# A change to a kernel

A Trainium2 kernel in Tile. Each change is traced through the code before it is run; then its result is given, and at the end why.

## The inputs

From the reference program:

~~~python
kernel_name = 'mk_conv_attn_hybrid_d4_conv_nhwc96_6cbbf9'
~~~

The reference program's inputs, by name, type and shape:

~~~text
x: float32 [4, 64, 64, 96]
L0_conv_W_in: float32 [384, 96]
L0_conv_conv_w: float32 [192, 192, 3, 3]
L0_conv_conv_b: float32 [192]
L0_conv_x_proj_w: float32 [38, 192]
L0_conv_dt_proj_w: float32 [192, 6]
L0_conv_dt_proj_b: float32 [192]
L0_conv_A_logs: float32 [192, 16]
L0_conv_Ds: float32 [192]
L0_conv_W_out: float32 [96, 192]
L1_conv_dw_kernel: float32 [3, 3, 1, 96]
L1_conv_dw_bias: float32 [96]
L1_conv_pw_kernel: float32 [1, 1, 96, 96]
L1_conv_pw_bias: float32 [96]
L1_conv_gamma: float32 [96]
L1_conv_beta: float32 [96]
L1_conv_moving_mean: float32 [96]
L1_conv_moving_var: float32 [96]
L2_attn_Wqkv: float32 [96, 288]
L2_attn_bqkv: float32 [288]
L2_attn_Wff: float32 [96, 96]
L2_attn_bff: float32 [96]
L2_ffn_W1: float32 [384, 96]
L2_ffn_b1: float32 [384]
L2_ffn_W2: float32 [96, 384]
L2_ffn_b2: float32 [96]
L3_attn_w1: float32 [192, 96]
L3_attn_bn1_gamma: float32 [192]
L3_attn_bn1_beta: float32 [192]
L3_attn_bn1_mean: float32 [192]
L3_attn_bn1_var: float32 [192]
L3_attn_r: float32 [192, 192]
L3_attn_i: float32 [192, 192]
L3_attn_rb: float32 [192]
L3_attn_ib: float32 [192]
L3_attn_w2: float32 [96, 192]
L3_attn_bn2_gamma: float32 [96]
L3_attn_bn2_beta: float32 [96]
L3_attn_bn2_mean: float32 [96]
L3_attn_bn2_var: float32 [96]
L3_ffn_W1: float32 [384, 96]
L3_ffn_b1: float32 [384]
L3_ffn_W2: float32 [96, 384]
L3_ffn_b2: float32 [96]
~~~

## The kernel

This version passes the check below. Parts that the changes do not touch are left out, as marked.

~~~python
from contextlib import ExitStack
from itertools import chain, islice
import numpy as np
import concourse.bass as bass
import concourse.tile as tile
from concourse import mybir
from concourse._compat import with_exitstack
F32 = mybir.dt.float32
F16 = mybir.dt.float16
F8 = mybir.dt.float8e5
AF = mybir.ActivationFunctionType
ALU = mybir.AluOpType
PSUM = bass.MemoryType.PSUM
DRAM = bass.MemoryType.DRAM
NB = 4
HW = 64
L = HW * HW
C = 96
DI = 192
NS = 16
NG = DI // 8
RK = 6
BLK = 512
NBLK = L // BLK
RPB = BLK // HW
HID = 384
N1 = 64
def conv_taps():
    return [(1, 1)] + [(y, x) for y in range(3) for x in range(3) if (y, x) != (1, 1)]
def tap_window(ky, kx, r0):
    dy, dx = ky - 1, kx - 1
    ra, rb = max(0, -dy - r0), min(RPB, HW - dy - r0)
    ca, cb = max(0, -dx), min(HW, HW - dx)
    return dy, dx, ra, rb, ca, cb
CH = 1024
NCH = L // CH
@with_exitstack
def layer0(ctx: ExitStack, tc: tile.TileContext, a: dict, x1):
    nc = tc.nc
    cp = ctx.enter_context(tc.tile_pool(name="a_const", bufs=1))
    big = ctx.enter_context(tc.tile_pool(name="a_big", bufs=1))
    wk = ctx.enter_context(tc.tile_pool(name="a_work", bufs=1))
    dr = ctx.enter_context(tc.tile_pool(name="a_dram", bufs=1, space=DRAM))
    ps = ctx.enter_context(tc.tile_pool(name="a_psum", bufs=1, space=PSUM))
    def const(name, shape, src):
        t = cp.tile(shape, F32, tag=name, name=name)
        nc.sync.dma_start(t, src)
        return t
    gavg = const("gavg", [C, C], a["gavg"])
    w_in = const("w_in", [C, 2 * DI], a["w_inT"])
    conv_w = const("conv_w", [C, 2, 9, DI], a["convT"])
    conv_b = const("conv_b", [C, 2], a["conv_b"])
    xproj = const("xproj", [C, 2, RK + 2 * NS], a["xprojT"])
    dt_w = const("dt_w", [RK, DI], a["dt_wT"])
    dt_b = const("dt_b", [C, 2], a["dt_b"])
    w_out = const("w_out", [C, 2, C], a["w_outT"])
    red = const("red", [128, 32], a["red"])
    d4 = const("d4", [C, 2], a["ds"])
    nega = const("nega", [128, NG], a["a_logs"])
    nc.vector.tensor_scalar(d4, d4, 4.0, None, ALU.mult)
    nc.scalar.activation(nega, nega, AF.Exp)
    one = cp.tile([C, 2], F32, tag="one", name="one")
    nc.vector.memset(one[:, 0:1], 1.0)
    nc.vector.memset(one[:, 1:2], -1.0)
    nc.vector.tensor_scalar(nega, nega, -1.0, None, ALU.mult)
    def dram(name, shape):
        return [dr.tile(shape, F32, tag=f"{name}{b}", name=f"{name}{b}") for b in range(NB)]
    delta_s = [dram("delta_s", [DI, L]), dram("deltaT_s", [DI, L])]
    du_s = [dram("du_s", [DI, L]), dram("duT_s", [DI, L])]
    bc_s = [dram("bc_s", [2 * NS, L]), dram("bcT_s", [2 * NS, L])]
    y_s = [dram("y_s", [DI, L]), dram("yT_s", [DI, L])]
    y2_s = dram("y2_s", [DI, L])
    ud_s = dram("ud_s", [DI, L])
    sz_s = dram("sz_s", [DI, L])
    def k2(name, shape=(C, BLK)):
        return wk.tile(list(shape), F32, tag="k2", name=name, bufs=8)
    def k10(name):
        return wk.tile([C, RPB + 2, HW], F32, tag="k10", name=name, bufs=2)
    def pre_psum(name, rows=C, cols=BLK):
        t = ps.tile([128, BLK], F32, tag="pre", name=name, bufs=3)
        return t[:rows, :cols]
    def turn(src, dst):
        n = src.shape[0]
        t = wk.tile([C, L], F32, tag="turn", name="turn")
        nc.sync.dma_start(t[:n, :], src)
        for q in range(NCH):
            o = wk.tile([C, CH], F32, tag="turned", name="turned")
            w = CH // HW
            nc.scalar.copy(
                o[:n, :].rearrange("p (w h) -> p w h", h=HW),
                t[:n, :].rearrange("p (h w) -> p w h", w=HW)[:, q * w : (q + 1) * w, :],
            )
            nc.sync.dma_start(dst[:, q * CH : (q + 1) * CH], o[:n, :])
    def natural_exp():
        tc.keep_in_program_order(nc.scalar.preload_act_table_set("natural_log_exp_and_others"))
    def pre(b):
        x = a["xT"][:, b * L : (b + 1) * L]
        stats = wk.tile([C, NBLK, 6], F32, tag="stats", name="stats")
        for i in range(NBLK):
            xs = k2("xs")
            nc.sync.dma_start(xs, x[:, i * BLK : (i + 1) * BLK])
            nc.vector.bn_stats(stats[:, i, :], xs)
        mv = wk.tile([C, 2], F32, tag="mv", name="mv")
        nc.vector.bn_aggr(mv, stats.rearrange("p a b -> p (a b)"))
        gn = wk.tile([C, 4], F32, tag="gn", name="gn", bufs=2)
        pm = pre_psum("pm", C, 1)
        nc.tensor.matmul(pm, lhsT=gavg, rhs=mv[:, 0:1], start=True, stop=True)
        nc.vector.tensor_copy(gn[:, 2:3], pm)
        nc.vector.tensor_tensor(gn[:, 3:4], mv[:, 0:1], gn[:, 2:3], ALU.subtract)
        nc.vector.tensor_tensor(gn[:, 3:4], gn[:, 3:4], gn[:, 3:4], ALU.mult)
        nc.vector.tensor_tensor(gn[:, 3:4], gn[:, 3:4], mv[:, 1:2], ALU.add)
        pv = pre_psum("pv", C, 1)
        nc.tensor.matmul(pv, lhsT=gavg, rhs=gn[:, 3:4], start=True, stop=True)
        nc.vector.tensor_scalar(gn[:, 3:4], pv, 1e-5, None, ALU.add)
        nc.scalar.activation(gn[:, 3:4], gn[:, 3:4], AF.Sqrt)
        nc.vector.reciprocal(gn[:, 0:1], gn[:, 3:4])
        nc.vector.tensor_tensor(gn[:, 1:2], gn[:, 2:3], gn[:, 0:1], ALU.mult)
        nc.vector.tensor_scalar(gn[:, 1:2], gn[:, 1:2], -1.0, None, ALU.mult)
        yield
        for i in range(NBLK):
            r0 = RPB * i
            lo, hi = max(r0 - 1, 0), min(r0 + RPB + 1, HW)
            n = hi - lo
            cols = slice(i * BLK, (i + 1) * BLK)
            xb = k10("xb")
            nc.sync.dma_start(
                xb[:, :n, :], x[:, lo * HW : hi * HW].rearrange("p (r w) -> p r w", w=HW)
            )
            nc.scalar.activation(
                xb[:, :n, :], xb[:, :n, :], AF.Identity, scale=gn[:, 0:1], bias=gn[:, 1:2]
            )
            xp = wk.tile([C, 2, RPB + 2, HW], F32, tag="xp", name="xp")
            for c in range(2):
                for ra, rb in ((0, 5), (5, n)):
                    p = pre_psum("p_xp", C, (rb - ra) * HW)
                    nc.tensor.matmul(
                        p, lhsT=w_in[:, c * C : (c + 1) * C], rhs=xb[:, ra:rb, :],
                        start=True, stop=True,
                    )
                    nc.scalar.copy(xp[:, c, ra:rb, :], p.rearrange("p (r w) -> p r w", w=HW))
            yield
            u = wk.tile([C, 2, BLK], F32, tag="u", name="u", bufs=2)
            for oc in range(2):
                p = pre_psum("p_conv").rearrange("p (r w) -> p r w", w=HW)
                todo = [(t, kc) for t in conv_taps() for kc in range(2)]
                for k, ((ky, kx), kc) in enumerate(todo):
                    dy, dx, ra, rb, ca, cb = tap_window(ky, kx, r0)
                    at = r0 + dy - lo
                    nc.tensor.matmul(
                        p[:, ra:rb, ca:cb],
                        lhsT=conv_w[:, kc, ky * 3 + kx, oc * C : (oc + 1) * C],
                        rhs=xp[:, kc, at + ra : at + rb, ca + dx : cb + dx],
                        start=(k == 0), stop=(k == len(todo) - 1),
                    )
                nc.scalar.activation(
                    u[:, oc, :], p.rearrange("p r w -> p (r w)"), AF.Silu,
                    bias=conv_b[:, oc : oc + 1],
                )
            for c in range(2):
                p = pre_psum("p_z")
                nc.tensor.matmul(
                    p, lhsT=w_in[:, DI + c * C : DI + (c + 1) * C],
                    rhs=xb[:, r0 - lo : r0 - lo + RPB, :], start=True, stop=True,
                )
                sz = k2("sz")
                nc.scalar.activation(sz, p, AF.Silu)
                nc.sync.dma_start(sz_s[b][c * C : (c + 1) * C, cols], sz)
            natural_exp()
            for c in range(2):
                ud = k2("ud")
                nc.scalar.mul(ud, u[:, c, :], d4[:, c : c + 1])
                nc.sync.dma_start(ud_s[b][c * C : (c + 1) * C, cols], ud)
            yield
            px = pre_psum("p_xd", RK + 2 * NS)
            for c in range(2):
                nc.tensor.matmul(
                    px, lhsT=xproj[:, c, :], rhs=u[:, c, :], start=(c == 0), stop=(c == 1)
                )
            xd = k2("xd", (RK + 2 * NS, BLK))
            nc.scalar.copy(xd, px)
            nc.sync.dma_start(bc_s[0][b][:, cols], xd[RK : RK + 2 * NS, :])
            for c in range(2):
                rows = slice(c * C, (c + 1) * C)
                p = pre_psum("p_dt")
                nc.tensor.matmul(p, lhsT=dt_w[:, rows], rhs=xd[:RK, :], start=True, stop=True)
                e = k2("e")
                r = k2("r")
                nc.scalar.activation(e, p, AF.Abs, bias=dt_b[:, c : c + 1])
                nc.scalar.activation(r, p, AF.Relu, bias=dt_b[:, c : c + 1])
                nc.scalar.activation(e, e, AF.Exp, scale=-1.0)
                w = k2("w")
                nc.scalar.activation(w, e, AF.Identity, bias=one[:, 0:1])
                lg = k2("lg")
                nc.scalar.activation(lg, w, AF.Ln)
                nc.scalar.activation(w, w, AF.Identity, bias=one[:, 1:2])
                nc.gpsimd.tensor_tensor(w, w, e, ALU.subtract)
                nc.gpsimd.tensor_tensor(r, r, lg, ALU.add)
                nc.gpsimd.tensor_tensor(r, r, w, ALU.subtract)
                nc.sync.dma_start(delta_s[0][b][rows, cols], r)
                du = k2("du")
                nc.gpsimd.tensor_tensor(du, r, u[:, c, :], ALU.mult)
                nc.sync.dma_start(du_s[0][b][rows, cols], du)
            yield
    def turns(b):
        turn(bc_s[0][b], bc_s[1][b])
        yield
        for c in range(2):
            rows = slice(c * C, (c + 1) * C)
            turn(delta_s[0][b][rows, :], delta_s[1][b][rows, :])
            yield
            turn(du_s[0][b][rows, :], du_s[1][b][rows, :])
            yield
    def turn_back(b):
        for c in range(2):
            rows = slice(c * C, (c + 1) * C)
            turn(y_s[1][b][rows, :], y2_s[b][rows, :])
            yield
    def post(b):
        for i in range(NBLK):
            cols = slice(i * BLK, (i + 1) * BLK)
            p = pre_psum("p_out")
            for c in range(2):
                rows = slice(c * C, (c + 1) * C)
                y, y2, u = k2("y_in"), k2("y2_in"), k2("u_in")
                nc.sync.dma_start(y, y_s[0][b][rows, cols])
                nc.sync.dma_start(y2, y2_s[b][rows, cols])
                nc.sync.dma_start(u, ud_s[b][rows, cols])
                nc.gpsimd.tensor_tensor(y, y, u, ALU.add)
                sz = k2("sz_in")
                nc.sync.dma_start(sz, sz_s[b][rows, cols])
                nc.gpsimd.tensor_tensor(y, y, y2, ALU.add)
                nc.gpsimd.tensor_tensor(y, y, sz, ALU.mult)
                nc.tensor.matmul(p, lhsT=w_out[:, c, :], rhs=y, start=(c == 0), stop=(c == 1))
            xr = k2("xr")
            nc.sync.dma_start(xr, a["xT"][:, b * L + i * BLK : b * L + (i + 1) * BLK])
            nc.vector.tensor_tensor(xr, p, xr, ALU.add)
            nc.scalar.activation(xr, xr, AF.Relu)
            nc.sync.dma_start(x1[b][:, cols], xr)
            yield
    def chunk(q):
        return slice(q * CH, (q + 1) * CH)
    def load(b, g, o):
        rows = slice(g * 8, (g + 1) * 8)
        dl, du = [], []
        for q in range(NCH):
            for dst, src, n, tag, bufs in ((dl, delta_s, "dl", "dl", 7), (du, du_s, "B", "B", 8)):
                t = big.tile([128, CH], F32, tag=tag, name=n, bufs=bufs)
                nc.sync.dma_start(
                    t, src[o][b][rows, chunk(q)].unsqueeze(0).broadcast_to([NS, 8, CH])
                )
                dst.append(t)
        return dl, du
    def inputs(du, rep):
        for q in range(NCH):
            nc.gpsimd.tensor_tensor(du[q], du[q], rep[q], ALU.mult)
    def decay(g, dl, q):
        pa = ps.tile([128, CH], F32, tag="pa", name="pa", bufs=2)
        nc.scalar.activation(pa, dl[q], AF.Exp, scale=nega[:, g : g + 1])
        return pa
    def scan(b, g, o, dl, B, rep, beside):
        rows = slice(g * 8, (g + 1) * 8)
        S = []
        for q in range(NCH):
            pa = decay(g, dl, q)
            s = big.tile([128, CH], F32, tag="S", name="S", bufs=6)
            nc.vector.tensor_tensor_scan(
                s, pa, B[q], S[-1][:, CH - 1 : CH] if S else 0.0, ALU.mult, ALU.add
            )
            S.append(s)
        beside()
        last = None
        for q in reversed(range(NCH)):
            if q < NCH - 1:
                pa = decay(g, dl, q)
            nc.vector.tensor_tensor_scan(
                B[q][:, ::-1], pa[:, ::-1], B[q][:, ::-1],
                last[:, 0:1] if last is not None else 0.0, ALU.mult, ALU.add,
            )
            last = B[q]
            nc.vector.tensor_tensor(S[q], S[q], B[q], ALU.add)
            nc.gpsimd.tensor_tensor(S[q], S[q], rep[q], ALU.mult)
            if q % 2 == 1:
                py = ps.tile([128, BLK], F32, tag="py", name="py")
            for k in range(2):
                at = 32 * (2 * (q % 2) + k)
                nc.tensor.matmul(
                    py[at : at + 32, :], lhsT=red, rhs=S[q][:, k * BLK : (k + 1) * BLK],
                    start=True, stop=True,
                )
            if q % 2 == 0:
                ys = wk.tile([128, BLK], F32, tag="ys", name="ys", bufs=2)
                nc.scalar.copy(ys, py)
                for j in range(4):
                    i = 2 * q + j
                    nc.sync.dma_start(
                        y_s[o][b][rows, i * BLK : (i + 1) * BLK], ys[32 * j : 32 * j + 8, :]
                    )
    def replicas(b, o):
        both = []
        for k in range(2):
            both.append([])
            for q in range(NCH):
                t = big.tile([128, CH], F32, tag=f"rep{k}", name=f"rep{k}", bufs=NCH)
                nc.sync.dma_start(
                    t, bc_s[o][b][k * NS : (k + 1) * NS, chunk(q)].unsqueeze(1).broadcast_to([NS, 8, CH])
                )
                both[k].append(t)
        return both
    halves = [(b, o) for b in range(NB) for o in ((0, 1) if b < NB - 1 else (1, 0))]
    phases = [(b, g, o) for b, o in halves for g in range(NG)]
    def beside_half(h):
        b, o = halves[h]
        first = h % 2 == 0
        steps = []
        if h == 0:
            steps.append((turns(0), 5))
        if first and b > 0:
            steps += [(turn_back(b - 1), 2), (post(b - 1), NBLK)]
        if first and b + 1 < NB:
            steps.append((before[b + 1], NBLK + 1 if b == 0 else 1))
        if not first and b + 1 < NB:
            steps.append((before[b + 1], 2 * NBLK if b == 0 else 3 * NBLK))
            steps.append((turns(b + 1), 5))
        if not first and b + 1 == NB:
            steps.append((turn_back(b), 2))
        return steps
    before = [pre(b) for b in range(NB)]
    for _ in before[0]:
        pass
    rep = replicas(*halves[0])
    loaded = load(*phases[0])
    inputs(loaded[1], rep[0])
    for n, (b, g, o) in enumerate(phases):
        if g == 0:
            steps = beside_half(n // NG)
            aside = chain(*(islice(s, k) for s, k in steps))
            n_aside = sum(k for _, k in steps)
            done = 0
        nxt = phases[n + 1] if n + 1 < len(phases) else None
        ahead = []
        def beside():
            nonlocal done
            if nxt is not None:
                ahead.append(replicas(nxt[0], nxt[2]) if g == NG - 1 else rep)
                ahead.append(load(*nxt))
                inputs(ahead[1][1], ahead[0][0])
            while done < min(n_aside, -(-n_aside * (g + 1) // (NG - 3))):
                next(aside)
                done += 1
        scan(b, g, o, *loaded, rep[1], beside)
        if ahead:
            rep, loaded = ahead
    for _ in post(NB - 1):
        pass
@with_exitstack
def layers123(ctx: ExitStack, tc: tile.TileContext, a: dict, x1, out):
    nc = tc.nc
    cp = ctx.enter_context(tc.tile_pool(name="b_const", bufs=1))
    big = ctx.enter_context(tc.tile_pool(name="b_big", bufs=2))
    setup = ExitStack()
    tmp = setup.enter_context(tc.tile_pool(name="b_setup", bufs=4))
    ps = ctx.enter_context(tc.tile_pool(name="b_psum", bufs=6, space=PSUM))
    def psum(name, rows=128, cols=BLK, tag="mm", bufs=6):
        return ps.tile([128, BLK], F32, tag=tag, name=name, bufs=bufs)[:rows, :cols]
    turn = [0]
    def evacuate(dst, src, relu=False):
        turn[0] ^= 1
        if turn[0]:
            nc.scalar.activation(dst, src, AF.Relu if relu else AF.Copy)
        elif relu:
            nc.vector.tensor_scalar(dst, src, 0.0, None, ALU.max)
        else:
            nc.vector.tensor_copy(dst, src)
    def const(name, shape, src):
        t = cp.tile(shape, F32, tag=name, name=name)
        nc.sync.dma_start(t, src)
        return t
    def scratch(name, shape):
        return tmp.tile(shape, F32, tag="w_tmp", name=name)
# ... lines 380 to 384 left out
    def rsqrt(t, eps):
        nc.vector.tensor_scalar(t, t, eps, None, ALU.add)
        nc.scalar.activation(t, t, AF.Sqrt)
        nc.vector.reciprocal(t, t)
# ... lines 389 to 391 left out
    taps = cp.tile([C, 9, C], F32, tag="taps", name="taps")
    for t in range(9):
        nc.vector.tensor_scalar(taps[:, t, :], pw, dw[:, t : t + 1], None, ALU.mult)
    l1s = cp.tile([C, 2], F32, tag="l1s", name="l1s")
# ... lines 396 to 410 left out
    def quantised(name, shape, src):
        t = scratch(name + "_f", shape)
        nc.sync.dma_start(t, src)
        q = cp.tile(shape, F8, tag=name, name=name)
        nc.vector.tensor_copy(q, t, saturate=False)
        return q
    def ffn_weights(n):
        w1 = quantised(f"w1_{n}", [C, HID], a[f"{n}_W1T"])
        w2 = quantised(f"w2_{n}", [128, 3, C], a[f"{n}_W2T"])
        biases = []
        for k, shape in (("b1", [128, 3]), ("b2", [C, 1])):
            q = quantised(f"{k}q_{n}", shape, a[f"{n}_{k}"])
            t = cp.tile(shape, F32, tag=f"{k}_{n}", name=f"{k}_{n}")
            nc.vector.tensor_copy(t, q)
            biases.append(t)
        return w1, w2, *biases
    ffn2 = ffn_weights("L2")
    ffn3 = ffn_weights("L3")
    w1s = cp.tile([C + 1, DI], F32, tag="w1s", name="w1s")
# ... lines 430 to 439 left out
    filt = cp.tile([128, DI], F32, tag="filt", name="filt")
    nc.sync.dma_start(filt[0:N1, :], a["rd"].broadcast_to([N1, DI]))
    nc.sync.dma_start(filt[N1:128, :], a["idg"].broadcast_to([N1, DI]))
    imp = cp.tile([128, DI], F32, tag="imp", name="imp")
# ... lines 444 to 450 left out
    s2 = cp.tile([C, 2], F32, tag="s2", name="s2")
# ... lines 452 to 457 left out
    wk = ctx.enter_context(tc.tile_pool(name="b_work", bufs=2))
    def blk(i):
        return slice(i * BLK, (i + 1) * BLK)
    def b16(name):
        return big.tile([128, L], F32, tag="b16", name=name, bufs=2)
# ... lines 463 to 479 left out
    def layernorm(t, dst):
        xc = dst if dst.dtype == F32 else b16("xc")[:C, :]
        for h in range(2):
            half = range(h * NBLK // 2, (h + 1) * NBLK // 2)
            pv = psum("p_var", 128, 16, tag="acc", bufs=2)
            for i in half:
# ... lines 486 to 488 left out
                sq = wk.tile([C, BLK], F32, tag="sq", name="sq")
# ... lines 490 to 496 left out
            rs = wk.tile([128, 16], F32, tag="rs", name="rs")
# ... lines 498 to 515 left out
    def attention(t):
# ... lines 517 to 519 left out
        for i in range(NBLK):
# ... lines 521 to 524 left out
            lt = wk.tile([128, 4, C + 1], F32, tag="lt", name="lt")
# ... lines 526 to 532 left out
        def small(name, rows, cols=C):
            return wk.tile([rows, cols], F32, tag="at", name=name, bufs=4)
        def product(name, rows, lhsT, rhs):
            p = psum("p_" + name, rows, C)
            nc.tensor.matmul(p, lhsT=lhsT, rhs=rhs, start=True, stop=True)
            return p
# ... lines 539 to 548 left out
        bias = wk.tile([C, 1], F32, tag="at_bias", name="at_bias")
# ... lines 550 to 558 left out
    def feed_forward(t, weights, done=None):
        w1, w2, b1, b2 = weights
        q = wk.tile([C, L], F8, tag="q8", name="q8", bufs=1)
        layernorm(t, q)
        for i in range(NBLK):
            y = wk.tile([128, 3, BLK], F16, tag="y16", name="y16")
# ... lines 565 to 572 left out
            h = wk.tile([128, 3, BLK], F8, tag="h8", name="h8")
# ... lines 574 to 579 left out
            z = wk.tile([C, BLK], F16, tag="z16", name="z16")
# ... lines 581 to 585 left out
    def spectral(t):
# ... lines 587 to 591 left out
        for hc in range(3):
            hs = slice(hc * N1, (hc + 1) * N1)
            hb = big.tile([128, N1, N1], F32, tag="hb", name="hb", bufs=2)
# ... lines 595 to 607 left out
            z = big.tile([128, N1, N1], F32, tag="z", name="z", bufs=3)
# ... lines 609 to 618 left out
        os_ = [
            big.tile([128, N1, C // 2], F32, tag="hb", name=f"o{k}", bufs=2) for k in range(2)
        ]
        for k0 in range(0, N1, 4):
            if k0 % 8 == 0:
                tw = wk.tile([128, 8, 128], F32, tag="tw", name="tw")
# ... lines 625 to 633 left out
            ya = wk.tile([128, 4, 128], F32, tag="ya", name="ya")
            yb = wk.tile([N1, 4, 128], F32, tag="yb", name="yb")
# ... lines 636 to 643 left out
        vs = [big.tile([128, N1 // 2, C], F32, tag="z", name=f"v{k}", bufs=3) for k in range(2)]
# ... lines 645 to 660 left out
        for n0 in range(0, N1, 8):
            tw = wk.tile([128, 8, N1], F32, tag="itw", name="itw")
# ... lines 663 to 670 left out
            o = wk.tile([C, 8, N1], F32, tag="o_bn", name="o_bn")
# ... lines 672 to 675 left out
    for b in range(NB):
        t = big.tile([C, L], F32, tag="t", name="t", bufs=2)
# ... lines 678 to 680 left out
        spectral(t)
        def store(i):
            nc.sync.dma_start(out[:, b * L + i * BLK : b * L + (i + 1) * BLK], t[:, blk(i)])
        feed_forward(t, ffn3, store)
def kernel_body(tc: tile.TileContext, a: dict, out):
    with tc.tile_pool(name="x1", bufs=1, space=DRAM) as dr:
        x1 = [dr.tile([C, L], F32, tag=f"x1_{b}", name=f"x1_{b}") for b in range(NB)]
        layer0(tc, a, x1)
        layers123(tc, a, x1, out)
def host_layout(i):
    f = lambda v: np.ascontiguousarray(v)
    cols = lambda v, n: f(v.reshape(n, -1).T)
# ... lines 693 to 741 left out
    turn = lambda k: np.exp(2j * np.pi * (k % L) / L)
    def pairs(m, axis):
        return f(
            np.concatenate(
                [np.concatenate([m.real, m.imag], axis), np.concatenate([-m.imag, m.real], axis)]
            ).astype(np.float32)
        )
# ... lines 749 to 756 left out
def kernel(**inputs):
# ... lines 758 to 761 left out
    for name, v in host_layout({k: np.asarray(v) for k, v in inputs.items()}).items():
        arrays[f"in_{name}"] = v
        args[name] = nc.dram_tensor(
            f"in_{name}", v.shape, mybir.dt.from_np(v.dtype), kind="ExternalInput"
        ).ap()
    out = nc.dram_tensor("out_0", (C, NB * L), F32, kind="ExternalOutput").ap()
# ... lines 768 to 772 left out
~~~

## The check

Each version is built for the chip and then run in the instruction-level simulator with its race detector on. The run must end, and the outputs must be finite and agree with the reference within bounds. A version can fail by a data race, a semaphore race, a deadlock, NaN or inf, wrong values, a read of memory that it has not written, or a refusal by the build. The simulator fills memory that was never written with NaN and refuses most reads of bytes that still belong to an earlier tile. Tile gives a tile its slot at its first write; tiles of one tag take their slots in the order in which the code first writes them, while other ready work may be reordered; a deadlock over slots is found when the kernel is built. The race detector takes semaphore waits and drains, with what follows from them, as order. Queue order serves between TensorE's matmuls and transposes, except in the row-tile case below; on another engine it does not order a compute instruction's write after an earlier compute instruction's read, whatever the distance. It also counts as data races, when nothing orders them, two engines on one PSUM bank and 32-partition quadrant, reads included; two matmuls from different row tiles of one tiling mode into one bank and quadrant; and two Pool instructions in which different Q7 cores both read or both write the same 16 partitions, the cores being counted from each operand's start partition. A wait on an engine's compute instruction covers its earlier compute instructions. Most reads of SBUF or PSUM bytes last written under another tensor's name are refused, padding included.

## Change 1, to the kernel above

~~~diff
--- before.py
+++ after.py
@@ -1,5 +1,4 @@
 from contextlib import ExitStack
-from itertools import chain, islice
 import numpy as np
 import concourse.bass as bass
 import concourse.tile as tile
@@ -73,283 +72,416 @@
     ud_s = dram("ud_s", [DI, L])
     sz_s = dram("sz_s", [DI, L])
     def k2(name, shape=(C, BLK)):
-        return wk.tile(list(shape), F32, tag="k2", name=name, bufs=8)
+        return wk.tile(list(shape), F32, tag="k2", name=name, bufs=11)
     def k10(name):
         return wk.tile([C, RPB + 2, HW], F32, tag="k10", name=name, bufs=2)
     def pre_psum(name, rows=C, cols=BLK):
         t = ps.tile([128, BLK], F32, tag="pre", name=name, bufs=3)
         return t[:rows, :cols]
+    ordered = [False]
+    def natural_exp():
+        ins = nc.scalar.preload_act_table_set("natural_log_exp_and_others")
+        if not ordered[0]:
+            tc.keep_in_program_order(ins)
     def turn(src, dst):
         n = src.shape[0]
+        yield "short"
         t = wk.tile([C, L], F32, tag="turn", name="turn")
         nc.sync.dma_start(t[:n, :], src)
         for q in range(NCH):
-            o = wk.tile([C, CH], F32, tag="turned", name="turned")
+            yield "short"
+            o = wk.tile([C, CH], F32, tag="turned", name="turned", bufs=2)
             w = CH // HW
             nc.scalar.copy(
                 o[:n, :].rearrange("p (w h) -> p w h", h=HW),
                 t[:n, :].rearrange("p (h w) -> p w h", w=HW)[:, q * w : (q + 1) * w, :],
             )
-            nc.sync.dma_start(dst[:, q * CH : (q + 1) * CH], o[:n, :])
-    def natural_exp():
-        tc.keep_in_program_order(nc.scalar.preload_act_table_set("natural_log_exp_and_others"))
+            nc.scalar.dma_start(dst[:, q * CH : (q + 1) * CH], o[:n, :])
     def pre(b):
         x = a["xT"][:, b * L : (b + 1) * L]
         stats = wk.tile([C, NBLK, 6], F32, tag="stats", name="stats")
-        for i in range(NBLK):
-            xs = k2("xs")
-            nc.sync.dma_start(xs, x[:, i * BLK : (i + 1) * BLK])
-            nc.vector.bn_stats(stats[:, i, :], xs)
+        for i in range(0, NBLK, 2):
+            yield "short"
+            for k in (i, i + 1):
+                xs = k2("xs")
+                nc.sync.dma_start(xs, x[:, k * BLK : (k + 1) * BLK])
+                nc.vector.bn_stats(stats[:, k, :], xs)
+        yield "short"
         mv = wk.tile([C, 2], F32, tag="mv", name="mv")
         nc.vector.bn_aggr(mv, stats.rearrange("p a b -> p (a b)"))
         gn = wk.tile([C, 4], F32, tag="gn", name="gn", bufs=2)
         pm = pre_psum("pm", C, 1)
         nc.tensor.matmul(pm, lhsT=gavg, rhs=mv[:, 0:1], start=True, stop=True)
+        yield "short"
         nc.vector.tensor_copy(gn[:, 2:3], pm)
         nc.vector.tensor_tensor(gn[:, 3:4], mv[:, 0:1], gn[:, 2:3], ALU.subtract)
         nc.vector.tensor_tensor(gn[:, 3:4], gn[:, 3:4], gn[:, 3:4], ALU.mult)
         nc.vector.tensor_tensor(gn[:, 3:4], gn[:, 3:4], mv[:, 1:2], ALU.add)
         pv = pre_psum("pv", C, 1)
         nc.tensor.matmul(pv, lhsT=gavg, rhs=gn[:, 3:4], start=True, stop=True)
+        yield "short"
         nc.vector.tensor_scalar(gn[:, 3:4], pv, 1e-5, None, ALU.add)
+        yield "long"
         nc.scalar.activation(gn[:, 3:4], gn[:, 3:4], AF.Sqrt)
+        natural_exp()
+        yield "short"
         nc.vector.reciprocal(gn[:, 0:1], gn[:, 3:4])
         nc.vector.tensor_tensor(gn[:, 1:2], gn[:, 2:3], gn[:, 0:1], ALU.mult)
         nc.vector.tensor_scalar(gn[:, 1:2], gn[:, 1:2], -1.0, None, ALU.mult)
-        yield
+        def rows_of(i):
+            r0 = RPB * i
+            return r0, max(r0 - 1, 0), min(r0 + RPB + 1, HW)
+        def load_x(i):
+            _, lo, hi = rows_of(i)
+            xb = k10("xb")
+            nc.sync.dma_start(
+                xb[:, : hi - lo, :], x[:, lo * HW : hi * HW].rearrange("p (r w) -> p r w", w=HW)
+            )
+            return xb
+        nxt = load_x(0)
+        late = []
         for i in range(NBLK):
-            r0 = RPB * i
-            lo, hi = max(r0 - 1, 0), min(r0 + RPB + 1, HW)
+            r0, lo, hi = rows_of(i)
             n = hi - lo
             cols = slice(i * BLK, (i + 1) * BLK)
-            xb = k10("xb")
-            nc.sync.dma_start(
-                xb[:, :n, :], x[:, lo * HW : hi * HW].rearrange("p (r w) -> p r w", w=HW)
-            )
+            def store(dst, src):
+                late.append((dst, src))
+            def flush():
+                for dst, src in late:
+                    nc.sync.dma_start(dst, src)
+                late.clear()
+            yield "short"
+            flush()
+            xb = nxt
             nc.scalar.activation(
                 xb[:, :n, :], xb[:, :n, :], AF.Identity, scale=gn[:, 0:1], bias=gn[:, 1:2]
             )
+            if i + 1 < NBLK:
+                nxt = load_x(i + 1)
             xp = wk.tile([C, 2, RPB + 2, HW], F32, tag="xp", name="xp")
-            for c in range(2):
-                for ra, rb in ((0, 5), (5, n)):
+            parts = ((0, 5), (5, n))
+            def project(c):
+                ps_ = []
+                for ra, rb in parts:
                     p = pre_psum("p_xp", C, (rb - ra) * HW)
                     nc.tensor.matmul(
                         p, lhsT=w_in[:, c * C : (c + 1) * C], rhs=xb[:, ra:rb, :],
                         start=True, stop=True,
                     )
+                    ps_.append(p)
+                return ps_
+            def projected(c, ps_):
+                for (ra, rb), p in zip(parts, ps_):
                     nc.scalar.copy(xp[:, c, ra:rb, :], p.rearrange("p (r w) -> p r w", w=HW))
-            yield
+            p0 = project(0)
+            yield "short"
+            projected(0, p0)
+            p1 = project(1)
+            yield "short"
+            projected(1, p1)
             u = wk.tile([C, 2, BLK], F32, tag="u", name="u", bufs=2)
-            for oc in range(2):
-                p = pre_psum("p_conv").rearrange("p (r w) -> p r w", w=HW)
+            def conv(oc):
+                p = pre_psum("p_conv")
+                pr = p.rearrange("p (r w) -> p r w", w=HW)
                 todo = [(t, kc) for t in conv_taps() for kc in range(2)]
                 for k, ((ky, kx), kc) in enumerate(todo):
                     dy, dx, ra, rb, ca, cb = tap_window(ky, kx, r0)
                     at = r0 + dy - lo
                     nc.tensor.matmul(
-                        p[:, ra:rb, ca:cb],
+                        pr[:, ra:rb, ca:cb],
                         lhsT=conv_w[:, kc, ky * 3 + kx, oc * C : (oc + 1) * C],
                         rhs=xp[:, kc, at + ra : at + rb, ca + dx : cb + dx],
                         start=(k == 0), stop=(k == len(todo) - 1),
                     )
-                nc.scalar.activation(
-                    u[:, oc, :], p.rearrange("p r w -> p (r w)"), AF.Silu,
-                    bias=conv_b[:, oc : oc + 1],
-                )
-            for c in range(2):
+                return p
+            def gate(c):
                 p = pre_psum("p_z")
                 nc.tensor.matmul(
                     p, lhsT=w_in[:, DI + c * C : DI + (c + 1) * C],
                     rhs=xb[:, r0 - lo : r0 - lo + RPB, :], start=True, stop=True,
                 )
+                return p
+            pc = [conv(0)]
+            yield "short"
+            pc.append(conv(1))
+            yield "short"
+            pz = [gate(0)]
+            yield "long"
+            nc.scalar.activation(u[:, 0, :], pc[0], AF.Silu, bias=conv_b[:, 0:1])
+            pz.append(gate(1))
+            nc.scalar.activation(u[:, 1, :], pc[1], AF.Silu, bias=conv_b[:, 1:2])
+            for c in range(2):
                 sz = k2("sz")
-                nc.scalar.activation(sz, p, AF.Silu)
-                nc.sync.dma_start(sz_s[b][c * C : (c + 1) * C, cols], sz)
+                nc.scalar.activation(sz, pz[c], AF.Silu)
+                nc.scalar.dma_start(sz_s[b][c * C : (c + 1) * C, cols], sz)
             natural_exp()
+            yield "short"
             for c in range(2):
                 ud = k2("ud")
                 nc.scalar.mul(ud, u[:, c, :], d4[:, c : c + 1])
-                nc.sync.dma_start(ud_s[b][c * C : (c + 1) * C, cols], ud)
-            yield
+                nc.scalar.dma_start(ud_s[b][c * C : (c + 1) * C, cols], ud)
             px = pre_psum("p_xd", RK + 2 * NS)
             for c in range(2):
                 nc.tensor.matmul(
                     px, lhsT=xproj[:, c, :], rhs=u[:, c, :], start=(c == 0), stop=(c == 1)
                 )
+            yield "short"
             xd = k2("xd", (RK + 2 * NS, BLK))
             nc.scalar.copy(xd, px)
-            nc.sync.dma_start(bc_s[0][b][:, cols], xd[RK : RK + 2 * NS, :])
-            for c in range(2):
-                rows = slice(c * C, (c + 1) * C)
+            nc.scalar.dma_start(bc_s[0][b][:, cols], xd[RK : RK + 2 * NS, :])
+            def step(c):
                 p = pre_psum("p_dt")
-                nc.tensor.matmul(p, lhsT=dt_w[:, rows], rhs=xd[:RK, :], start=True, stop=True)
-                e = k2("e")
-                r = k2("r")
+                nc.tensor.matmul(
+                    p, lhsT=dt_w[:, c * C : (c + 1) * C], rhs=xd[:RK, :], start=True, stop=True
+                )
+                return p
+            def exponentials(c, p):
+                e, r = k2("e"), k2("r")
                 nc.scalar.activation(e, p, AF.Abs, bias=dt_b[:, c : c + 1])
                 nc.scalar.activation(r, p, AF.Relu, bias=dt_b[:, c : c + 1])
                 nc.scalar.activation(e, e, AF.Exp, scale=-1.0)
-                w = k2("w")
+                return e, r
+            def logarithms(e):
+                w, lg = k2("w"), k2("lg")
                 nc.scalar.activation(w, e, AF.Identity, bias=one[:, 0:1])
-                lg = k2("lg")
                 nc.scalar.activation(lg, w, AF.Ln)
                 nc.scalar.activation(w, w, AF.Identity, bias=one[:, 1:2])
+                return w, lg
+            def sums(c, e, r, w, lg):
+                rows = slice(c * C, (c + 1) * C)
                 nc.gpsimd.tensor_tensor(w, w, e, ALU.subtract)
                 nc.gpsimd.tensor_tensor(r, r, lg, ALU.add)
+                yield "short"
                 nc.gpsimd.tensor_tensor(r, r, w, ALU.subtract)
-                nc.sync.dma_start(delta_s[0][b][rows, cols], r)
+                store(delta_s[0][b][rows, cols], r)
                 du = k2("du")
                 nc.gpsimd.tensor_tensor(du, r, u[:, c, :], ALU.mult)
-                nc.sync.dma_start(du_s[0][b][rows, cols], du)
-            yield
+                store(du_s[0][b][rows, cols], du)
+            pd = step(0)
+            yield "short"
+            e0, r0_ = exponentials(0, pd)
+            pd = step(1)
+            yield "short"
+            w0, lg0 = logarithms(e0)
+            yield "short"
+            e1, r1 = exponentials(1, pd)
+            for k in sums(0, e0, r0_, w0, lg0):
+                yield k
+                flush()
+                w1, lg1 = logarithms(e1)
+            yield "short"
+            flush()
+            for k in sums(1, e1, r1, w1, lg1):
+                yield k
+        yield "short"
+        flush()
     def turns(b):
-        turn(bc_s[0][b], bc_s[1][b])
-        yield
+        yield from turn(bc_s[0][b], bc_s[1][b])
         for c in range(2):
             rows = slice(c * C, (c + 1) * C)
-            turn(delta_s[0][b][rows, :], delta_s[1][b][rows, :])
-            yield
-            turn(du_s[0][b][rows, :], du_s[1][b][rows, :])
-            yield
+            yield from turn(delta_s[0][b][rows, :], delta_s[1][b][rows, :])
+            yield from turn(du_s[0][b][rows, :], du_s[1][b][rows, :])
     def turn_back(b):
         for c in range(2):
             rows = slice(c * C, (c + 1) * C)
-            turn(y_s[1][b][rows, :], y2_s[b][rows, :])
-            yield
+            yield from turn(y_s[1][b][rows, :], y2_s[b][rows, :])
     def post(b):
+        def load(i, c):
+            rows, cols = slice(c * C, (c + 1) * C), slice(i * BLK, (i + 1) * BLK)
+            ts = []
+            for name, src in (("y_in", y_s[0]), ("u_in", ud_s), ("y2_in", y2_s), ("sz_in", sz_s)):
+                t = k2(name)
+                nc.sync.dma_start(t, src[b][rows, cols])
+                ts.append(t)
+            return ts
+        yield "short"
+        held = load(0, 0)
         for i in range(NBLK):
             cols = slice(i * BLK, (i + 1) * BLK)
             p = pre_psum("p_out")
             for c in range(2):
-                rows = slice(c * C, (c + 1) * C)
-                y, y2, u = k2("y_in"), k2("y2_in"), k2("u_in")
-                nc.sync.dma_start(y, y_s[0][b][rows, cols])
-                nc.sync.dma_start(y2, y2_s[b][rows, cols])
-                nc.sync.dma_start(u, ud_s[b][rows, cols])
+                yield "short"
+                y, u, y2, sz = held
+                if (i, c) != (NBLK - 1, 1):
+                    held = load(i + c, 1 - c)
                 nc.gpsimd.tensor_tensor(y, y, u, ALU.add)
-                sz = k2("sz_in")
-                nc.sync.dma_start(sz, sz_s[b][rows, cols])
                 nc.gpsimd.tensor_tensor(y, y, y2, ALU.add)
+                yield "short"
                 nc.gpsimd.tensor_tensor(y, y, sz, ALU.mult)
                 nc.tensor.matmul(p, lhsT=w_out[:, c, :], rhs=y, start=(c == 0), stop=(c == 1))
             xr = k2("xr")
             nc.sync.dma_start(xr, a["xT"][:, b * L + i * BLK : b * L + (i + 1) * BLK])
+            yield "short"
             nc.vector.tensor_tensor(xr, p, xr, ALU.add)
             nc.scalar.activation(xr, xr, AF.Relu)
-            nc.sync.dma_start(x1[b][:, cols], xr)
-            yield
+            nc.scalar.dma_start(x1[b][:, cols], xr)
     def chunk(q):
         return slice(q * CH, (q + 1) * CH)
-    def load(b, g, o):
-        rows = slice(g * 8, (g + 1) * 8)
-        dl, du = [], []
-        for q in range(NCH):
-            for dst, src, n, tag, bufs in ((dl, delta_s, "dl", "dl", 7), (du, du_s, "B", "B", 8)):
-                t = big.tile([128, CH], F32, tag=tag, name=n, bufs=bufs)
-                nc.sync.dma_start(
-                    t, src[o][b][rows, chunk(q)].unsqueeze(0).broadcast_to([NS, 8, CH])
-                )
-                dst.append(t)
-        return dl, du
-    def inputs(du, rep):
-        for q in range(NCH):
-            nc.gpsimd.tensor_tensor(du[q], du[q], rep[q], ALU.mult)
-    def decay(g, dl, q):
-        pa = ps.tile([128, CH], F32, tag="pa", name="pa", bufs=2)
-        nc.scalar.activation(pa, dl[q], AF.Exp, scale=nega[:, g : g + 1])
-        return pa
-    def scan(b, g, o, dl, B, rep, beside):
-        rows = slice(g * 8, (g + 1) * 8)
-        S = []
-        for q in range(NCH):
-            pa = decay(g, dl, q)
-            s = big.tile([128, CH], F32, tag="S", name="S", bufs=6)
-            nc.vector.tensor_tensor_scan(
-                s, pa, B[q], S[-1][:, CH - 1 : CH] if S else 0.0, ALU.mult, ALU.add
-            )
-            S.append(s)
-        beside()
-        last = None
-        for q in reversed(range(NCH)):
-            if q < NCH - 1:
-                pa = decay(g, dl, q)
-            nc.vector.tensor_tensor_scan(
-                B[q][:, ::-1], pa[:, ::-1], B[q][:, ::-1],
-                last[:, 0:1] if last is not None else 0.0, ALU.mult, ALU.add,
-            )
-            last = B[q]
-            nc.vector.tensor_tensor(S[q], S[q], B[q], ALU.add)
-            nc.gpsimd.tensor_tensor(S[q], S[q], rep[q], ALU.mult)
-            if q % 2 == 1:
-                py = ps.tile([128, BLK], F32, tag="py", name="py")
-            for k in range(2):
-                at = 32 * (2 * (q % 2) + k)
-                nc.tensor.matmul(
-                    py[at : at + 32, :], lhsT=red, rhs=S[q][:, k * BLK : (k + 1) * BLK],
-                    start=True, stop=True,
-                )
-            if q % 2 == 0:
-                ys = wk.tile([128, BLK], F32, tag="ys", name="ys", bufs=2)
-                nc.scalar.copy(ys, py)
-                for j in range(4):
-                    i = 2 * q + j
-                    nc.sync.dma_start(
-                        y_s[o][b][rows, i * BLK : (i + 1) * BLK], ys[32 * j : 32 * j + 8, :]
-                    )
-    def replicas(b, o):
-        both = []
-        for k in range(2):
-            both.append([])
-            for q in range(NCH):
-                t = big.tile([128, CH], F32, tag=f"rep{k}", name=f"rep{k}", bufs=NCH)
-                nc.sync.dma_start(
-                    t, bc_s[o][b][k * NS : (k + 1) * NS, chunk(q)].unsqueeze(1).broadcast_to([NS, 8, CH])
-                )
-                both[k].append(t)
-        return both
     halves = [(b, o) for b in range(NB) for o in ((0, 1) if b < NB - 1 else (1, 0))]
     phases = [(b, g, o) for b, o in halves for g in range(NG)]
-    def beside_half(h):
+    N = len(phases)
+    dls, Bs, Ss, reps, pys = {}, {}, {}, {}, {}
+    def load_delta(n, q):
+        if n < N:
+            b, g, o = phases[n]
+            t = dls[n, q] = big.tile([128, CH], F32, tag="dl", name="dl", bufs=6)
+            nc.sync.dma_start(
+                t, delta_s[o][b][g * 8 : g * 8 + 8, chunk(q)].unsqueeze(0).broadcast_to([NS, 8, CH])
+            )
+    def load_du(n, q):
+        if n < N:
+            b, g, o = phases[n]
+            t = Bs[n, q] = big.tile([128, CH], F32, tag="B", name="B", bufs=8)
+            nc.sync.dma_start(
+                t, du_s[o][b][g * 8 : g * 8 + 8, chunk(q)].unsqueeze(0).broadcast_to([NS, 8, CH])
+            )
+    def load_rep(h, k, q):
+        if h < len(halves):
+            b, o = halves[h]
+            t = reps[h, k, q] = big.tile([128, CH], F32, tag=f"rep{k}", name=f"rep{k}", bufs=NCH)
+            nc.sync.dma_start(
+                t,
+                bc_s[o][b][k * NS : (k + 1) * NS, chunk(q)].unsqueeze(1).broadcast_to([NS, 8, CH]),
+            )
+    def times_b(n, q):
+        if n < N:
+            nc.gpsimd.tensor_tensor(Bs[n, q], Bs[n, q], reps[n // NG, 0, q], ALU.mult)
+    def times_c(n, q):
+        if n >= 0:
+            nc.gpsimd.tensor_tensor(Ss[n, q], Ss[n, q], reps[n // NG, 1, q], ALU.mult)
+    def decay(n, q):
+        if n < N:
+            pa = ps.tile([128, CH], F32, tag="pa", name="pa", bufs=2)
+            g = phases[n][1]
+            nc.scalar.activation(pa, dls[n, q], AF.Exp, scale=nega[:, g : g + 1])
+            return pa
+    def reduce(n, q):
+        if n < 0:
+            return
+        if q % 2 == 1:
+            pys[n, q // 2] = ps.tile([128, BLK], F32, tag="py", name="py")
+        py = pys[n, q // 2]
+        for k in range(2):
+            at = 32 * (2 * (q % 2) + k)
+            nc.tensor.matmul(
+                py[at : at + 32, :], lhsT=red, rhs=Ss[n, q][:, k * BLK : (k + 1) * BLK],
+                start=True, stop=True,
+            )
+    def result(n, half):
+        if n < 0:
+            return
+        b, g, o = phases[n]
+        ys = wk.tile([128, BLK], F32, tag="ys", name="ys", bufs=2)
+        nc.scalar.copy(ys, pys.pop((n, half)))
+        for j in range(4):
+            i = 4 * half + j
+            nc.scalar.dma_start(
+                y_s[o][b][g * 8 : g * 8 + 8, i * BLK : (i + 1) * BLK], ys[32 * j : 32 * j + 8, :]
+            )
+    aside = []
+    first = []
+    def piece(long=True):
+        while aside:
+            if not first:
+                first.append(next(aside[0], None))
+            if first[0] == "long" and not long:
+                return False
+            if first.pop() is not None:
+                first.append(next(aside[0], None))
+                return True
+            aside.pop(0)
+        return False
+    def surroundings(h):
         b, o = halves[h]
-        first = h % 2 == 0
-        steps = []
-        if h == 0:
-            steps.append((turns(0), 5))
-        if first and b > 0:
-            steps += [(turn_back(b - 1), 2), (post(b - 1), NBLK)]
-        if first and b + 1 < NB:
-            steps.append((before[b + 1], NBLK + 1 if b == 0 else 1))
-        if not first and b + 1 < NB:
-            steps.append((before[b + 1], 2 * NBLK if b == 0 else 3 * NBLK))
-            steps.append((turns(b + 1), 5))
-        if not first and b + 1 == NB:
-            steps.append((turn_back(b), 2))
-        return steps
-    before = [pre(b) for b in range(NB)]
-    for _ in before[0]:
+        if h % 2 == 0:
+            if h == 0:
+                yield from turns(0)
+            if b > 0:
+                yield from turn_back(b - 1)
+                yield from post(b - 1)
+            if b + 1 < NB:
+                yield from pre(b + 1)
+                yield from turns(b + 1)
+        elif b + 1 == NB:
+            yield from turn_back(b)
+    for _ in pre(0):
         pass
-    rep = replicas(*halves[0])
-    loaded = load(*phases[0])
-    inputs(loaded[1], rep[0])
-    for n, (b, g, o) in enumerate(phases):
-        if g == 0:
-            steps = beside_half(n // NG)
-            aside = chain(*(islice(s, k) for s, k in steps))
-            n_aside = sum(k for _, k in steps)
-            done = 0
-        nxt = phases[n + 1] if n + 1 < len(phases) else None
-        ahead = []
-        def beside():
-            nonlocal done
-            if nxt is not None:
-                ahead.append(replicas(nxt[0], nxt[2]) if g == NG - 1 else rep)
-                ahead.append(load(*nxt))
-                inputs(ahead[1][1], ahead[0][0])
-            while done < min(n_aside, -(-n_aside * (g + 1) // (NG - 3))):
-                next(aside)
-                done += 1
-        scan(b, g, o, *loaded, rep[1], beside)
-        if ahead:
-            rep, loaded = ahead
+    for q in range(NCH):
+        load_rep(0, 0, q)
+        load_du(0, q)
+        load_delta(0, q)
+        times_b(0, q)
+    for q in range(NCH):
+        load_rep(0, 1, q)
+        load_du(1, q)
+    with tc.manual_schedule():
+        ordered[0] = True
+        pa = decay(0, 0)
+        last = {}
+        for n in range(N + 1):
+            h = n // NG
+            end = n == N
+            for q in range(NCH):
+                if q == 0:
+                    load_du(n + 1, 3) if n > 0 else None
+                if q < 2:
+                    load_delta(n + 1, q)
+                if n % NG == 0 and n > 0 and q > 0:
+                    load_rep(h, 1, q - 1)
+                later = decay(n, q + 1) if q < 3 else decay(n, 2)
+                if q == 0:
+                    times_c(n - 1, 0)
+                times_b(n + 1, q)
+                if q == 0:
+                    result(n - 1, 1)
+                if q < 2:
+                    reduce(n - 1, 1 - q)
+                if q == 2:
+                    result(n - 1, 0)
+                if end:
+                    continue
+                s = Ss[n, q] = big.tile([128, CH], F32, tag="S", name="S", bufs=6)
+                nc.vector.tensor_tensor_scan(
+                    s, pa, Bs[n, q], Ss[n, q - 1][:, CH - 1 : CH] if q else 0.0, ALU.mult, ALU.add
+                )
+                if q < 3:
+                    pa = later
+                last[0] = later
+            if end:
+                break
+            if n % NG == 0 and n > 0:
+                load_rep(h, 1, 3)
+            if n % NG == 1:
+                aside.append(surroundings(h))
+            for k, q in enumerate(reversed(range(NCH))):
+                if k < 2:
+                    load_delta(n + 1, 2 + k)
+                if k > 0:
+                    load_du(n + 2, k - 1)
+                if n % NG == NG - 2:
+                    load_rep(h + 1, 0, k)
+                if k == 1:
+                    pa, later = later, decay(n, 1)
+                elif k == 2:
+                    pa, later = later, decay(n, 0)
+                elif k == 3:
+                    pa, later = later, decay(n + 1, 0)
+                R = Bs[n, q]
+                nc.vector.tensor_tensor_scan(
+                    R[:, ::-1], pa[:, ::-1], R[:, ::-1],
+                    Bs[n, q + 1][:, 0:1] if k else 0.0, ALU.mult, ALU.add,
+                )
+                nc.vector.tensor_tensor(Ss[n, q], Ss[n, q], R, ALU.add)
+                if k > 0:
+                    times_c(n, q + 1)
+                if k > 1:
+                    reduce(n, q + 2)
+                for _ in range(2 if k == 0 else 1):
+                    piece(long=k == 0)
+            pa = later
+        while piece():
+            pass
+    ordered[0] = False
     for _ in post(NB - 1):
         pass
 @with_exitstack
~~~

### Trace

1. The hunks, in order:
 - The `chain`/`islice` import goes.
 - `k2` bufs 8→11 and `turned` 1→2.
 - `natural_exp` pins order only while `ordered[0]` is false.
 - `turn`, `pre`, `turns`, `turn_back` and `post` become generators yielding "short"/"long". Several stores move to the scalar queue, and delta/du stores go through `late`/`flush`.
 - `load`/`scan`/`replicas` become per-chunk helpers with dictionaries. `dl` goes 7→6; `B` 8, `S` 6, `rep0`/`rep1` 4, `pa` 2, `py` 1, `ys` 2 stay.
 - The main loop runs inside `tc.manual_schedule()`, with `piece` feeding side work.

2. Space. PSUM: `pa` 2×2 banks, `pre` 3, `py` 1, so 8 banks. SBUF per partition: `big` holds 28 tiles of 4096 = 114688. Work holds `k2` 22528, `k10` 5120, `turn` 16384, `turned` 8192, `xp` 5120, `u` 8192, `ys` 4096 and about 300 of small tiles, so about 69.9 KB. Constants are about 18 KB, mostly `conv_w` 13824. The sum is about 202600 bytes, against 208 KiB = 212992 by the Trainium skill's SBUF page. It fits by about 10 KB.

3. Does each scan get the right `pa`? Forward: q=0 uses decay(n,0), `later` being decay 1; q=1 uses 1; q=2 uses 2, `later` being decay 3; q=3 uses 3, `later` being decay(n,2). Backward: k=0 (q=3) still has 3; k=1 takes 2 and makes decay 1; k=2 takes 1 and makes 0; k=3 takes 0 and makes decay(n+1,0). After the loop `pa = later`. Each new `pa` tile comes after the scan of the tile two before it, so two slots serve.

4. `dl` with 6. Last reads: dl(n,3) at forward q=2, dl(n,2) at q=3, dl(n,1) at k=1, dl(n,0) at k=2. Loads: (n+1,0) and (n+1,1) at q=0,1, making six; (n+1,2) and (n+1,3) at k=0,1. Chunks 3 and 2 are free by then. With slots taken from the free pool the count closes exactly.

5. `S` with 6: at phase n, S(n-1,1) and S(n-1,0) are still wanted, by `reduce(n-1, 1 - q)` at q=0,1. S(n-1,3) and S(n-1,2) were reduced at k=2,3. Two plus four is six. `py`: `result(n-1,1)` precedes `reduce(n-1,1)`, which opens the next tile, and `result(n-1,0)` comes at q=2. One slot serves.

6. `B` with 8. The prologue fills phases 0 and 1, all eight. At n=0, k=1, `load_du(n + 2, k - 1)` wants a ninth. B(0,3) was rewritten at k=0, but the scan at k=1 still reads `Bs[n, q + 1][:, 0:1]`, written after the load. Is that a slot deadlock? The load is on the sync queue and the reader on VectorE. That scan needs decay(0,2), whose `dl` was loaded long before, and B(0,2), already multiplied. Nothing it needs stands behind the blocked load. The same holds at k=2 and k=3: the load waits on that step's scan, and side-work VectorE instructions that need a later sync DMA come after the preceding scan, which frees the load ahead of them. With each engine's own order kept there is no cycle. If the manual schedule demanded one global order, the load could never take a slot. The printed lines do not settle that, so this is the main risk.

7. `rep0`: `load_rep(h + 1, 0, k)` runs backward in phase NG-2, after `times_b(n+1,·)` of the half's last phase. `rep1`: new chunk q-1 loads at q≥1 of the new half, after `times_c(n-1,0)` at q=0; chunk 3 follows before k=1 reads it. Both close.

8. Is side work finished before its DRAM rows are loaded? Each phase offers five pieces, of which only the first two may be "long". `turn` has 5 chunks, `turn_back` 10, `turns` 25, `post` 1+8·5=41, `pre` 9+8·14+1=122. Half 4 is tightest: it needs `turn_back(1)`, `post(1)`, `pre(3)` and `turns(3)`, all before `load_du(144,0)` in phase 142, since b=3 starts with o=1. It begins at phase 97. Pre's Sqrt lands at slot 58 and is pushed to 60. The first Silu goes from 67 to 70, the next from 84 to 85, then each block takes 15 slots: 100, 115, 130, 145, 160, 175. Pre ends at slot 184 and turns at 209, phase 138. The margin is three whole phases. Half 2 has the same count, phases 49 to 90, so nothing spills. Half 0's `turns(0)` takes 25 slots, done in phase 5, well before phase 22.

9. `y_s` of a finished half: the last phase's results are issued at q=0 and q=2 of the next phase, while side work is appended at n%NG==1. `turn_back(3)` runs in half 7 on o=1, finished. `post(3)` runs after n==N has issued the last `result`. Each read follows its writer in the code.

10. Side-work slots. `pre` PSUM: pc0, pc1 and pz0 make three; gate(1) comes after the Silu that reads pc0. `project(1)` comes after `projected(0)`. `k2`: `post` holds 4+4, then `xr` at most, nine. `pre` holds e, r, w, lg for two halves with e0 and lg0 already consumed, plus du, within eleven. `xb` has two, the next loaded once the previous block is done.

11. Does `late` lose a store? `sums(0)` appends after its yield; the `flush()` after the following "short" sends it. `sums(1)` is flushed at the next block's start or at the final flush. `store` belongs to the current iteration when called.

12. End cases: n=N gives `None` from `decay`, loads return, n-1≥0 results run; n=0 skips the previous-phase helpers. `piece` pops a finished generator on `None`. The Pool operands in `layer0` all start at partition 0, so core shares agree. GpSimd touches only SBUF.

13. Weighing. Data, order and side-work timing close; the DRAM deadline closes with phase 138 against 142. The riskiest access is `load_du(n+2,0)` against the scan's read of B(n,3). It closes by engine separation, with a build deadlock as the alternative. The forecast is a pass, with moderate confidence.

Verdict before the run: it passes the check (chance of passing: 66 in 100).

### Result

The version passed the check. It also gave the right result on a Trainium2 chip.

## Why change 1 passed

A near version produced NaN or inf:

~~~text
NonfiniteError: bc_s1_120 has 65536 nan elements, 50%
~~~

From that version to this one:

~~~diff
--- before.py
+++ after.py
@@ -379,13 +379,17 @@
                 y_s[o][b][g * 8 : g * 8 + 8, i * BLK : (i + 1) * BLK], ys[32 * j : 32 * j + 8, :]
             )
-    aside = iter(())
-    waiting = [None]
-    def pieces(n, most, long):
-        for _ in range(most):
-            if waiting[0] is None:
-                waiting[0] = next(aside, None)
-            if waiting[0] is None or (waiting[0] == "long" and not long):
-                return
-            waiting[0] = next(aside, None)
+    aside = []
+    first = []
+    def piece(long=True):
+        while aside:
+            if not first:
+                first.append(next(aside[0], None))
+            if first[0] == "long" and not long:
+                return False
+            if first.pop() is not None:
+                first.append(next(aside[0], None))
+                return True
+            aside.pop(0)
+        return False
     def surroundings(h):
         b, o = halves[h]
@@ -448,7 +452,6 @@
             if n % NG == 0 and n > 0:
                 load_rep(h, 1, 3)
-            if n % NG == 1 or n == 0:
-                if n % NG == 1:
-                    aside = surroundings(h)
+            if n % NG == 1:
+                aside.append(surroundings(h))
             for k, q in enumerate(reversed(range(NCH))):
                 if k < 2:
@@ -474,7 +477,8 @@
                 if k > 1:
                     reduce(n, q + 2)
-                pieces(n, 2 if k == 0 else 1, k == 0)
+                for _ in range(2 if k == 0 else 1):
+                    piece(long=k == 0)
             pa = later
-        for _ in aside:
+        while piece():
             pass
     ordered[0] = False
~~~

The likeliest place to break is side work that outlasts its half. Half 0's `turns(0)`, `pre(1)` and `turns(1)` start at n=1 with five pieces a phase. The long slots stretch them to slot 184, phase 37, while the next `surroundings` arrives at n=25. `aside.append(surroundings(h))` queues it behind the unfinished generator, and `aside.pop(0)` runs only when the head is exhausted. All ends before phase 46 loads b=1.

The near version had `aside = surroundings(h)`. At n=25 it dropped the rest of `pre(1)`, and half 1's generator is empty. Phases 1 to 24 give slots 0 to 119. The `bc_s[0][1]` stores fall at slots 47, 62, 77, 92 and 107, so five of eight blocks are written. Phase 46's `load_rep(h + 1, 0, 2)` reads blocks 4 and 5, of which only 4 exists: 16·8·512 = 65536 NaN of 131072, exactly the message's 50% on `bc_s1`. That this read is the one reported is likely; the message gives the tensor, the count and the share, not the read.

The deciding rule, that a replaced generator issues nothing more, is in the code; never-written memory being NaN is the check's.

The trace in hindsight. Step 8 decided it: its counts (25, 10, 41, 122, slots 184 and 209, phase 138 against 142) all recount correctly, and they hold only because work survives a half's boundary. One phrase there is false: "phases 49 to 90, so nothing spills". Half 2's work runs past n=73, where `surroundings(3)` is appended, so it does spill, and so does half 0's, from phase 25 to 37. The trace never tested the queue at that moment; step 12 touched only the `None` pop. Step 6's doubt about a slot cycle at `load_du(n + 2, k - 1)` is settled: the version built and ran, on the chip too. Step 6 rested partly on a guess about `manual_schedule`.

To carry over. When a change spreads generators over a loop and starts a new one each period, count slots to completion and check what happens to an unfinished generator at the handover, before the first read of what it writes.
